# A change to a kernel

A Trainium2 kernel in Tile for eight cores. Each change is traced through the code before it is run; then its result is given, and at the end why.

## The kernel

This version passes the check below.

~~~python
import math
import numpy as np
import ml_dtypes
import concourse.bass as bass
import concourse.tile as tile
from concourse import mybir
BF = mybir.dt.bfloat16
F32 = mybir.dt.float32
I32 = mybir.dt.int32
AF = mybir.ActivationFunctionType
OP = mybir.AluOpType
AX = mybir.AxisListType
T = 1024
NB = 2
D = 256
def input_shard_spec():
    return {"L0_attn_x": (("core_a", "core_b", "hbm"), None, None)}
def _constants():
    f = np.zeros((128, 128 * (1 + 8 + 8 + 16) + 128), np.float32)
    ident = np.eye(128, dtype=np.float32)
    ns = np.zeros((128, 8, 128), np.float32)
    rb = np.zeros((128, 8, 128), np.float32)
    for i in range(8):
        for c in range(4):
            for d in range(16):
                ns[32 * c + d, i, 16 * i + d] = 1
                rb[16 * i + d, i, 32 * c + d] = 1
    ss = np.zeros((128, 4, 32), np.float32)
    sb = np.zeros((128, 4, 4, 128), np.float32)
    for g in range(4):
        for j in range(4):
            ss[32 * j + 16, g, 4 * g + j] = 1
            ss[32 * j + 16, g, 16 + 4 * g + j] = 1
            for q in range(4):
                sb[32 * q + 4 * g + j, q, g, 32 * j : 32 * j + 32] = 1
    return (
        np.concatenate(
            [ident, ns.reshape(128, -1), rb.reshape(128, -1), ss.reshape(128, -1), sb.reshape(128, -1)],
            axis=1,
        ).astype(ml_dtypes.bfloat16),
        ident,
    )
MIX = [[0, 1, 2, 3], [5, 0, 3, 6], [6, 7, 0, 1], [7, 2, 5, 0]]
BSIGN = np.array([[1, 1, 1, 1], [-1, 1, -1, 1], [-1, 1, 1, -1], [-1, -1, 1, 1]], np.float32)
def kernel(tc: tile.TileContext, ins: dict, outs: list) -> None:
    nc = tc.nc
    I = {k.replace("L0_", ""): v for k, v in ins.items()}
    x_in = I["attn_x"]
    out = outs[0]
    cb_np, id_np = _constants()
    cb_dram = nc.inline_tensor(cb_np, name="const_bf")
    id_dram = nc.inline_tensor(id_np, name="const_id")
    sg_dram = nc.inline_tensor(BSIGN, name="const_sign")
    from contextlib import ExitStack
    with ExitStack() as es:
        P1 = es.enter_context(tc.sbuf_pool(name="p1", bufs=1))
        P2 = es.enter_context(tc.sbuf_pool(name="p2", bufs=2))
        PP = es.enter_context(tc.sbuf_pool(name="pp", bufs=18))
        PB = es.enter_context(tc.tile_pool(name="big", bufs=3, space=bass.MemoryType.PSUM))
        PM = es.enter_context(tc.tile_pool(name="misc", bufs=2, space=bass.MemoryType.PSUM))
        DR = es.enter_context(tc.tile_pool(name="dram", bufs=2, space=bass.MemoryType.DRAM))
        def big():
            return PB.tile([128, 2, 512], F32, name="big")
        def misc():
            return PM.tile([128, 512], F32, name="misc")
        xtok = P1.tile([128, NB, 8, D], BF, name="xtok")
        for b in range(NB):
            for hf in range(2):
                (nc.sync if hf == 0 else nc.scalar).dma_start(
                    out=xtok[:, b, 4 * hf : 4 * hf + 4, :],
                    in_=x_in[b, 512 * hf : 512 * hf + 512, :].rearrange("(n p) c -> p n c", p=128),
                )
            if b == 0:
                const = P1.tile([128, cb_np.shape[1]], BF, name="const")
                nc.sync.dma_start(out=const[:], in_=cb_dram[:, :])
                wst = {}
                for m in ("k", "q", "v"):
                    wst[m] = P1.tile([128, 8, 64], BF, name="wst_" + m)
                    for hf in range(2):
                        (nc.scalar if hf == 0 else nc.gpsimd).dma_start(
                            out=wst[m][64 * hf : 64 * hf + 64, 0:4, :],
                            in_=I["attn_%sW" % m][:, :, :].rearrange("w d o -> d w o"),
                        )
                bst = P1.tile([4, 4, 64], BF, name="bst")
                for n, m in enumerate("qkvo"):
                    nc.gpsimd.dma_start(out=bst[:, n, :], in_=I["attn_%sb" % m][:, :])
                sgn = P1.tile([4, 4], F32, name="sgn")
                nc.gpsimd.dma_start(out=sgn[:], in_=sg_dram[:, :])
        ident = const[:, 0:128]
        o_ = 128
        NSEL = const[:, o_ : o_ + 1024].rearrange("p (i m) -> p i m", i=8)
        o_ += 1024
        RBC = const[:, o_ : o_ + 1024].rearrange("p (i m) -> p i m", i=8)
        o_ += 1024
        SSEL = const[:, o_ : o_ + 128].rearrange("p (g m) -> p g m", g=4)
        o_ += 128
        SBC = const[:, o_ : o_ + 2048].rearrange("p (q g m) -> p q g m", q=4, g=4)
        identf = P1.tile([128, 128], F32, name="identf")
        nc.sync.dma_start(out=identf[:], in_=id_dram[:, :])
        wq = P1.tile([128, 2, 4, 4, 32], BF, name="wq")
        wk = P1.tile([128, 2, 4, 4, 32], BF, name="wk")
        wv = P1.tile([128, 2, 4, 64], BF, name="wv")
        nc.gpsimd.memset(wk[:], 0.0)
        nc.gpsimd.memset(wq[:], 0.0)
        bl = P1.tile([4, 2, 4, 4, 32], BF, name="bl")
        nc.vector.memset(bl[:], 0.0)
        ones4 = P1.tile([4, 128], BF, name="ones4")
        nc.vector.memset(ones4[:], 1.0)
        V = [P1.tile([128, 8, 288], BF, name="V%d" % b) for b in range(NB)]
        for b in range(NB):
            nc.gpsimd.memset(V[b][:], 1.0)
        def build(m, dst, engs):
            nc.vector.tensor_scalar_mul(wst[m][:, 4:8, :], wst[m][:, 0:4, :], -1.0)
            n = 0
            for ci in range(4):
                h0 = 64 * (ci % 2)
                kc = ci // 2
                for co in range(4):
                    src = wst[m][h0 : h0 + 64, MIX[ci][co], :]
                    if m != "v":
                        s = src.rearrange("p (g d) -> p g d", g=4)
                        d = dst[h0 : h0 + 64, kc, :, co, 0:16]
                    else:
                        s = src
                        d = dst[h0 : h0 + 64, kc, co, :]
                    e = engs[n % len(engs)]
                    n += 1
                    if e is nc.scalar:
                        e.copy(d, s)
                    else:
                        e.tensor_copy(d, s)
        build("k", wk, [nc.vector, nc.scalar, nc.gpsimd])
        build("q", wq, [nc.vector, nc.scalar, nc.gpsimd])
        for co in range(4):
            nc.vector.tensor_scalar_mul(
                bl[:, :, :, co, 0:16],
                bst[:, 0:2, :].rearrange("p m (g d) -> p m g d", g=4),
                sgn[:, co : co + 1],
            )
        pb_ = misc()
        for m in range(2):
            for g in range(4):
                nc.tensor.matmul(
                    pb_[:, 4 * m + g : 4 * m + g + 1],
                    lhsT=bl[:, m, g, :, :].rearrange("p c d -> p (c d)"),
                    rhs=ones4[:, 0:1],
                    start=True,
                    stop=True,
                )
        bcol = P1.tile([128, 8], F32, name="bcol")
        nc.vector.tensor_copy(bcol[:], pb_[:, 0:8])
        blr = P1.tile([4, 2, 4, 64], BF, name="blr")
        for co in range(4):
            nc.vector.tensor_scalar_mul(blr[:, :, co, :], bst[:, 2:4, :], sgn[:, co : co + 1])
        pr_ = misc()
        nc.tensor.matmul(
            pr_[:], lhsT=ones4[:], rhs=blr[:].rearrange("p m c o -> p (m c o)"), start=True, stop=True
        )
        brow = P1.tile([128, 2, 256], F32, name="brow")
        nc.vector.tensor_copy(brow[:], pr_[:].rearrange("p (m o) -> p m o", m=2))
        xT = [P1.tile([128, 2, T], BF, name="xT%d" % b) for b in range(NB)]
        KT = [P1.tile([128, 4, T], BF, name="KT%d" % b) for b in range(NB)]
        QT = [P1.tile([128, 4, T], BF, name="QT%d" % b) for b in range(NB)]
        def xpose(b, hf, head):
            t = misc()
            tb = t[:].bitcast(BF).rearrange("p (k n) -> p k n", k=2)
            for i in range(4):
                for kc in range(2):
                    nc.tensor.transpose(
                        tb[:, kc, 128 * i : 128 * i + 128],
                        xtok[:, b, 4 * hf + i, 128 * kc : 128 * kc + 128],
                        ident,
                    )
            nc.vector.tensor_copy(xT[b][:, :, 512 * hf : 512 * hf + 512], tb)
        class Norm:
            pass
        def norm_begin(b, m, head):
            st = Norm()
            st.b, st.m, st.head = b, m, head
            st.qb = P1.tile([128, 8, 512], BF, name="qb")
            st.sq = P1.tile([128, 8, 512], BF, name="sq")
            st.w = wq if m == "q" else wk
            st.mi = 0 if m == "q" else 1
            return st
        def norm_proj(st, pair):
            t = big()
            for h in range(2):
                i = 2 * pair + h
                blk, g = i // 4, i % 4
                for kc in range(2):
                    nc.tensor.matmul(
                        t[:, h, :],
                        lhsT=st.w[:, kc, g, :, :].rearrange("p c d -> p (c d)"),
                        rhs=xT[st.b][:, kc, 512 * blk : 512 * blk + 512],
                        start=(kc == 0),
                        stop=(kc == 1),
                    )
            for h in range(2):
                i = 2 * pair + h
                g = i % 4
                col = bcol[:, 4 * st.mi + g : 4 * st.mi + g + 1]
                nc.vector.tensor_scalar_add(st.qb[:, i, :], t[:, h, :], col)
                if st.head:
                    nc.scalar.activation(st.sq[:, i, :], t[:, h, :], AF.Square, bias=col)
                else:
                    nc.gpsimd.tensor_tensor(st.sq[:, i, :], st.qb[:, i, :], st.qb[:, i, :], op=OP.mult)
        def newton(y, v, iters, pool, tag, last=None):
            sh = list(v.shape)
            vh = pool.tile(sh, F32, name=tag + "_vh")
            t = pool.tile(sh, F32, name=tag + "_t")
            nc.vector.tensor_scalar(
                y.bitcast(I32), v.bitcast(I32), -0.5, 1597463007.0, op0=OP.mult, op1=OP.add
            )
            nc.vector.tensor_scalar_mul(vh[:], v, -0.5)
            for k in range(iters):
                nc.vector.tensor_tensor(t[:], y, y, op=OP.mult)
                nc.vector.tensor_tensor(t[:], t[:], vh[:], op=OP.mult)
                dst = last if (last is not None and k == iters - 1) else y
                nc.vector.scalar_tensor_tensor(dst, t[:], 1.5, y, op0=OP.add, op1=OP.mult)
        def norm_sum(st):
            n2 = misc()
            for i in range(8):
                nc.tensor.matmul(n2[:], lhsT=NSEL[:, i, :], rhs=st.sq[:, i, :], start=(i == 0), stop=(i == 7))
            v = P1.tile([128, 512], F32, name="nv")
            y = P1.tile([128, 512], F32, name="ny")
            st.r = P1.tile([128, 512], BF, name="nr")
            nc.vector.tensor_scalar_add(v[:], n2[:], 1e-6)
            newton(y[:], v[:], 2, P1, "nn", last=st.r[:])
        def norm_mul(st, pair):
            t = big()
            dst = QT[st.b] if st.m == "q" else KT[st.b]
            for h in range(2):
                i = 2 * pair + h
                nc.tensor.matmul(t[:, h, :], lhsT=RBC[:, i, :], rhs=st.r[:], start=True, stop=True)
            for h in range(2):
                i = 2 * pair + h
                blk, g = i // 4, i % 4
                nc.vector.tensor_tensor(
                    dst[:, g, 512 * blk : 512 * blk + 512], st.qb[:, i, :], t[:, h, :], op=OP.mult
                )
        def vproj(b, pr):
            t = misc()
            for h in range(2):
                st = 2 * pr + h
                for kc in range(2):
                    nc.tensor.matmul(
                        t[:, 256 * h : 256 * h + 256],
                        lhsT=xT[b][:, kc, 128 * st : 128 * st + 128],
                        rhs=wv[:, kc, :, :].rearrange("p c o -> p (c o)"),
                        start=(kc == 0),
                        stop=(kc == 1),
                    )
            for h in range(2):
                st = 2 * pr + h
                nc.vector.tensor_tensor(
                    V[b][:, st, 0:272].rearrange("p (h d) -> p h d", d=17)[:, :, 0:16],
                    t[:, 256 * h : 256 * h + 256].rearrange("p (h d) -> p h d", d=16),
                    brow[:, 0, :].rearrange("p (h d) -> p h d", d=16),
                    op=OP.add,
                )
        def proj_pieces(b, head):
            ps = []
            ps.append(lambda: xpose(b, 0, head))
            ps.append(lambda: xpose(b, 1, head))
            for m in ("k", "q"):
                box = {}
                def beg(m=m, box=box):
                    box["s"] = norm_begin(b, m, head)
                    norm_proj(box["s"], 0)
                ps.append(beg)
                for pr in range(1, 4):
                    ps.append(lambda pr=pr, box=box: norm_proj(box["s"], pr))
                ps.append(lambda box=box: norm_sum(box["s"]))
                for pr in range(4):
                    ps.append(lambda pr=pr, box=box: norm_mul(box["s"], pr))
            for pr in range(4):
                ps.append(lambda pr=pr: vproj(b, pr))
            return ps
        pro = proj_pieces(0, True)
        for p in pro[:-4]:
            p()
        build("v", wv, [nc.gpsimd, nc.vector])
        for p in pro[-4:]:
            p()
        wo = P1.tile([128, 4, 256], BF, name="wo")
        wg = P1.tile([128, 2, 1536], BF, name="wg")
        wu = P1.tile([128, 2, 1536], BF, name="wu")
        wd = P1.tile([128, 12, 256], BF, name="wd")
        rw = P1.tile([128, 2, 16], F32, name="rw")
        cbias = P1.tile([128, 16], F32, name="cbias")
        def late_weights():
            ps = []
            def loads():
                nc.gpsimd.memset(wo[:], 0.0)
                ost = P1.tile([16, 4, 8, 64], BF, name="ost", tag="qb")
                for g in range(4):
                    nc.sync.dma_start(
                        out=ost[:, g, 0:4, :],
                        in_=I["attn_oW"][:, 16 * g : 16 * g + 16, :].rearrange("w d o -> d w o"),
                    )
                for kc in range(2):
                    for w, nm in ((wg, "gate"), (wu, "up")):
                        nc.sync.dma_start(
                            out=w[:, kc, 0:1024].rearrange("p (e h) -> p e h", e=16),
                            in_=I["ffn_%s_w" % nm][:, 128 * kc : 128 * kc + 128, :].rearrange("e p h -> p e h"),
                        )
                nc.sync.dma_start(
                    out=wd[:, 0:8, :],
                    in_=I["ffn_down_w"][:, :, :].rearrange("(k e) h c -> (e h) k c", e=2),
                )
                return ost
            box = {}
            def p0():
                box["ost"] = loads()
                sst = P1.tile([128, 3, 4, 256], BF, name="sst", tag="sq")
                nc.sync.dma_start(
                    out=sst[:, 0], in_=I["ffn_shared_gate_w"][:, :].rearrange("(n p) c -> p n c", p=128)
                )
                nc.sync.dma_start(
                    out=sst[:, 1], in_=I["ffn_shared_up_w"][:, :].rearrange("(n p) c -> p n c", p=128)
                )
                nc.sync.dma_start(
                    out=sst[:, 2].rearrange("p a c -> p (a c)").rearrange("p (n s) -> p n s", n=2),
                    in_=I["ffn_shared_down_w"][:, :].rearrange("(n p) s -> p n s", p=128),
                )
                rst = P1.tile([16, 256], BF, name="rst")
                nc.sync.dma_start(out=rst[:], in_=I["ffn_router_w"][:, :])
                cst = P1.tile([128, 16], BF, name="cst")
                nc.sync.dma_start(
                    out=cst[:], in_=I["ffn_correction_bias"][:].unsqueeze(0).partition_broadcast(128)
                    if False
                    else bass_bcast(I["ffn_correction_bias"], 128, 16)
                )
                box.update(sst=sst, rst=rst, cst=cst)
            ps.append(p0)
            def p1():
                ost = box["ost"]
                nc.gpsimd.tensor_scalar(ost[:, :, 4:8, :], ost[:, :, 0:4, :], -1.0, 0.0, op0=OP.mult, op1=OP.add)
                for ci in range(4):
                    for co in range(4):
                        nc.gpsimd.tensor_copy(
                            wo[32 * ci : 32 * ci + 16, :, 64 * co : 64 * co + 64], ost[:, :, MIX[ci][co], :]
                        )
                nc.gpsimd.tensor_copy(cbias[:], box["cst"][:])
            ps.append(p1)
            def tr(which, half):
                sst = box["sst"]
                t = misc()
                tb = t[:].bitcast(BF)
                if which < 2:
                    dst = (wg, wu)[which]
                    for kc in range(2):
                        for i in range(2):
                            n = 2 * half + i
                            nc.tensor.transpose(
                                tb[:, 256 * kc + 128 * i : 256 * kc + 128 * i + 128],
                                sst[:, which, n, 128 * kc : 128 * kc + 128],
                                ident,
                            )
                    nc.vector.tensor_copy(
                        dst[:, :, 1024 + 256 * half : 1024 + 256 * half + 256],
                        tb[:, 0:512].rearrange("p (k n) -> p k n", k=2),
                    )
                else:
                    src = sst[:, 2].rearrange("p a c -> p (a c)").rearrange("p (n s) -> p n s", n=2)
                    for i in range(2):
                        ch = 2 * half + i
                        for n in range(2):
                            nc.tensor.transpose(
                                tb[:, 256 * i + 128 * n : 256 * i + 128 * n + 128],
                                src[:, n, 128 * ch : 128 * ch + 128],
                                ident,
                            )
                    nc.vector.tensor_scalar_mul(
                        wd[:, 8 + 2 * half : 10 + 2 * half, :],
                        tb[:, 0:512].rearrange("p (k n) -> p k n", k=2),
                        0.5,
                    )
            for which in range(3):
                for half in range(2):
                    ps.append(lambda which=which, half=half: tr(which, half))
            def rt():
                t = misc()
                tb = t[:].bitcast(BF)
                for kc in range(2):
                    nc.tensor.transpose(
                        tb[:, 16 * kc : 16 * kc + 16], box["rst"][:, 128 * kc : 128 * kc + 128], ident[0:16, 0:16]
                    )
                nc.vector.tensor_copy(rw[:], tb[:, 0:32].rearrange("p (k e) -> p k e", k=2))
            ps.append(rt)
            return ps
        def bass_bcast(h, p, n):
            a = h[:]
            return bass.AP(tensor=a.tensor, offset=a.offset, ap=[[0, p], [1, n]])
        class Blk:
            pass
        def attn_units(b, t0, TB):
            nsc = 512 // TB
            U = 8 // nsc
            B = Blk()
            B.b, B.t0, B.TB = b, t0, TB
            B.P = {}
            B.O = P2.tile([128, 4, TB], BF, name="O")
            def unit(g, u):
                tl = [big(), big()]
                for s in range(nsc):
                    sc = nsc * u + s
                    for j in range(4):
                        nc.tensor.matmul(
                            tl[j // 2][:, j % 2, s * TB : (s + 1) * TB],
                            lhsT=KT[b][32 * j : 32 * j + 32, g, 128 * sc : 128 * sc + 128],
                            rhs=QT[b][32 * j : 32 * j + 32, g, t0 : t0 + TB],
                            start=True,
                            stop=True,
                        )
                for k in range(2):
                    p = PP.tile([128, 2, 512], BF, name="P")
                    nc.scalar.activation(p[:], tl[k][:], AF.Exp, scale=0.25)
                    B.P[(g, u, k)] = p
            def burst(g):
                av = misc()
                for sc in range(8):
                    u, s = sc // nsc, sc % nsc
                    for j in range(4):
                        h = 4 * j + g
                        nc.tensor.matmul(
                            av[32 * j : 32 * j + 32, 0:TB],
                            lhsT=V[b][:, sc, 17 * h : 17 * h + 32],
                            rhs=B.P[(g, u, j // 2)][:, j % 2, s * TB : (s + 1) * TB],
                            start=(sc == 0),
                            stop=(sc == 7),
                        )
                nc.vector.tensor_copy(B.O[:, g, :], av[:, 0:TB])
            B.units = [(g, u) for g in range(4) for u in range(U)]
            B.U = U
            B.unit, B.burst = unit, burst
            return B
        def post_pieces(B):
            b, t0, TB = B.b, B.t0, B.TB
            nq = TB // 128
            ps = []
            S = Blk()
            def sums():
                cs = misc()
                for q in range(nq):
                    for g in range(4):
                        nc.tensor.matmul(
                            cs[32 * q : 32 * q + 32, 0:128],
                            lhsT=SSEL[:, g, :],
                            rhs=B.O[:, g, 128 * q : 128 * q + 128],
                            start=(g == 0),
                            stop=(g == 3),
                        )
                S.rc = P2.tile([128, 128], BF, name="rc")
                with nc.allow_low_precision(reason="softmax denominators, used in bf16"):
                    nc.vector.reciprocal(S.rc[0 : 32 * nq, :], cs[0 : 32 * nq, 0:128])
                S.On = P1.tile([128, 4, TB], BF, name="On")
            ps.append(sums)
            def bc(g):
                t = misc()
                for q in range(nq):
                    nc.tensor.matmul(
                        t[:, 128 * q : 128 * q + 128],
                        lhsT=SBC[0 : 32 * nq, q, g, :],
                        rhs=S.rc[0 : 32 * nq, :],
                        start=True,
                        stop=True,
                    )
                nc.vector.tensor_tensor(S.On[:, g, :], B.O[:, g, :], t[:, 0:TB], op=OP.mult)
            for g in range(4):
                ps.append(lambda g=g: bc(g))
            def ln_stats(y, mv, i):
                st = P2.tile([128, 6], F32, name="bst6")
                nc.vector.bn_stats(st[:], y)
                nc.vector.bn_aggr(mv[:, i, :], st[:])
            def ln_rstd(mv, n, tag):
                v = P2.tile([128, n], F32, name=tag + "v")
                y = P2.tile([128, n], F32, name=tag + "y")
                nc.vector.tensor_scalar_add(v[:], mv[:, 0:n, 1], 1e-5)
                newton(y[:], v[:], 3, P2, tag)
                return y
            def oproj(pr):
                if pr == 0:
                    S.y = P1.tile([128, 4, 256], F32, name="y1", tag="qb")
                    S.mv = P2.tile([128, 4, 2], F32, name="mv1")
                n = min(2, nq)
                t = misc()
                for i in range(n):
                    tt = 2 * pr + i
                    xt = (t0 // 128) + tt
                    xb = P2.tile([128, 256], F32, name="xb")
                    nc.gpsimd.tensor_tensor(xb[:], xtok[:, b, xt, :], brow[:, 1, :], op=OP.add)
                    for g in range(4):
                        nc.tensor.matmul(
                            t[:, 256 * i : 256 * i + 256],
                            lhsT=S.On[:, g, 128 * tt : 128 * tt + 128],
                            rhs=wo[:, g, :],
                            start=(g == 0),
                            stop=(g == 3),
                        )
                    nc.vector.tensor_tensor(S.y[:, tt, :], t[:, 256 * i : 256 * i + 256], xb[:], op=OP.add)
                    ln_stats(S.y[:, tt, :], S.mv, tt)
            for pr in range(max(1, nq // 2)):
                ps.append(lambda pr=pr: oproj(pr))
            def ln1():
                S.x1 = P1.tile([128, 4, 256], F32, name="x1")
                r = ln_rstd(S.mv, nq, "l1")
                for tt in range(nq):
                    nc.vector.tensor_scalar(
                        S.x1[:, tt, :], S.y[:, tt, :], S.mv[:, tt, 0:1], r[:, tt : tt + 1],
                        op0=OP.subtract, op1=OP.mult,
                    )
            ps.append(ln1)
            FB = min(256, TB)
            for f in range(TB // FB):
                ps += ffn_pieces(S, b, t0 + f * FB, f * FB // 128, FB, ln_stats, ln_rstd)
            return ps
        blk_no = [0]
        def ffn_pieces(S, b, t0, tt0, FB, ln_stats, ln_rstd):
            nt = FB // 128
            nch = 512 // FB
            F = Blk()
            ps = []
            def xt():
                t = misc()
                for kc in range(2):
                    for i in range(nt):
                        nc.tensor.transpose(
                            t[:, FB * kc + 128 * i : FB * kc + 128 * i + 128],
                            S.x1[:, tt0 + i, 128 * kc : 128 * kc + 128],
                            identf[:],
                        )
                F.xb = P2.tile([128, 2, FB], BF, name="x1Tb")
                F.xf = P1.tile([128, 2, FB], F32, name="x1Tf", tag="ny")
                tv = t[:, 0 : 2 * FB].rearrange("p (k n) -> p k n", k=2)
                nc.vector.tensor_copy(F.xb[:], tv)
                nc.vector.tensor_copy(F.xf[:], tv)
                F.h = P2.tile([128, 12, FB], BF, name="h")
            ps.append(xt)
            def router():
                n = nt
                t = misc()
                for i in range(n):
                    for kc in range(2):
                        nc.tensor.matmul(
                            t[:, 16 * i : 16 * i + 16],
                            lhsT=F.xf[:, kc, 128 * i : 128 * i + 128],
                            rhs=rw[:, kc, :],
                            start=(kc == 0),
                            stop=(kc == 1),
                        )
                R = lambda nm, sh: P1.tile([128] + sh, F32, name="r_" + nm)
                G = nc.vector
                s = R("s", [n, 16])
                sb = R("sb", [n, 16])
                nc.scalar.activation(s[:].rearrange("p n e -> p (n e)"), t[:, 0 : 16 * n], AF.Exp, scale=-1.0)
                G.tensor_scalar_add(s[:], s[:], 1.0)
                G.reciprocal(s[:], s[:])
                G.tensor_tensor(sb[:], s[:], cbias[:].unsqueeze(1).to_broadcast([128, n, 16]), op=OP.add)
                q = sb[:].rearrange("p n (g e) -> p (n g) e", g=4)
                mx = R("mx", [4 * n, 2])
                sm = R("sm", [4 * n, 2])
                gs = R("gs", [4 * n])
                g2 = R("g2", [4 * n])
                G.tensor_tensor(mx[:], q[:, :, 0:2], q[:, :, 2:4], op=OP.max)
                G.tensor_tensor(sm[:], q[:, :, 0:2], q[:, :, 2:4], op=OP.add)
                G.tensor_tensor(gs[:], mx[:, :, 0], mx[:, :, 1], op=OP.add)
                G.tensor_tensor(g2[:], sm[:, :, 0], sm[:, :, 1], op=OP.max)
                G.tensor_tensor(gs[:], gs[:], g2[:], op=OP.max)
                gt = R("gt", [n, 4, 4])
                eq = R("eq", [n, 4, 4])
                gv = gs[:].rearrange("p (n g) -> p n g", g=4)
                other = gv.unsqueeze(2).to_broadcast([128, n, 4, 4])
                mine = gv.unsqueeze(3).to_broadcast([128, n, 4, 4])
                G.tensor_tensor(gt[:], other, mine, op=OP.is_gt)
                G.tensor_tensor(eq[:], other, mine, op=OP.is_equal)
                G.tensor_tensor(eq[:], eq[:], tri[:].unsqueeze(1).to_broadcast([128, n, 4, 4]), op=OP.mult)
                G.tensor_tensor(gt[:], gt[:], eq[:], op=OP.add)
                rk = R("rk", [n, 4])
                G.reduce_sum(rk[:], gt[:], axis=AX.X)
                G.tensor_scalar(rk[:], rk[:], 1.5, -1e30, op0=OP.is_gt, op1=OP.mult)
                mk = R("mk", [n, 16])
                G.tensor_tensor(
                    mk[:].rearrange("p n (g e) -> p n g e", g=4),
                    sb[:].rearrange("p n (g e) -> p n g e", g=4),
                    rk[:].unsqueeze(3).to_broadcast([128, n, 4, 4]),
                    op=OP.add,
                )
                t8 = R("t8", [n, 8])
                rep = R("rep", [n, 16])
                for i in range(n):
                    G.max(t8[:, i, :], mk[:, i, :])
                G.tensor_copy(t8[:, :, 4:8], t8[:, :, 0:4])
                for i in range(n):
                    G.match_replace(rep[:, i, :], t8[:, i, :], mk[:, i, :], 1e30)
                G.tensor_tensor(rep[:], rep[:], mk[:], op=OP.not_equal)
                G.tensor_tensor(s[:], s[:], rep[:], op=OP.mult)
                ws = R("ws", [n])
                G.reduce_sum(ws[:], s[:], axis=AX.X)
                G.tensor_scalar_add(ws[:], ws[:], 1e-20)
                G.reciprocal(ws[:], ws[:])
                G.tensor_scalar_mul(ws[:], ws[:], 0.5)
                G.tensor_tensor(s[:], s[:], ws[:].unsqueeze(2).to_broadcast([128, n, 16]), op=OP.mult)
                t2 = misc()
                for i in range(n):
                    nc.tensor.transpose(t2[0:16, 128 * i : 128 * i + 128], s[:, i, :], identf[:])
                ct = P2.tile([16, FB], BF, name="ct")
                G.tensor_copy(ct[:], t2[0:16, 0:FB])
                cd = DR.tile([16, 256], BF, name="cd")
                nc.sync.dma_start(out=cd[:, 0:FB], in_=ct[:])
                F.cb = P1.tile([128, 8, FB], BF, name="cb", tag="sq")
                a = cd[:, 0:FB]
                for e1 in range(2):
                    nc.sync.dma_start(
                        out=F.cb[64 * e1 : 64 * e1 + 64, :, :],
                        in_=bass.AP(
                            tensor=a.tensor, offset=a.offset + 256 * e1, ap=[[0, 64], [512, 8], [1, FB]]
                        ),
                    )
            ps.append(router)
            def chunk(c0):
                t = big()
                for half, w in ((0, wg), (1, wu)):
                    for i in range(nch):
                        c = c0 + i
                        for kc in range(2):
                            nc.tensor.matmul(
                                t[:, half, FB * i : FB * i + FB],
                                lhsT=w[:, kc, 128 * c : 128 * c + 128],
                                rhs=F.xb[:, kc, :],
                                start=(kc == 0),
                                stop=(kc == 1),
                            )
                th = P2.tile([128, 512], F32, name="th")
                a = P2.tile([128, 512], F32, name="a")
                nc.scalar.activation(th[:], t[:, 0, :], AF.Tanh, scale=0.5)
                nc.vector.scalar_tensor_tensor(a[:], th[:], 1.0, t[:, 0, :], op0=OP.add, op1=OP.mult)
                hv = F.h[:, c0 : c0 + nch, :].rearrange("p c n -> p (c n)")
                nc.vector.tensor_tensor(hv, a[:], t[:, 1, :], op=OP.mult)
                if c0 < 8:
                    nc.gpsimd.tensor_tensor(
                        hv, hv, F.cb[:, c0 : c0 + nch, :].rearrange("p c n -> p (c n)"), op=OP.mult
                    )
            for c0 in list(range(8, 12, nch)) + list(range(0, 8, nch)):
                ps.append(lambda c0=c0: chunk(c0))
            def down():
                t = misc()
                F.y = P1.tile([128, 2, 256], F32, name="y2", tag="nv")
                F.mv = P2.tile([128, 2, 2], F32, name="mv2")
                order = list(range(8, 12)) + list(range(8))
                for i in range(nt):
                    for n, c in enumerate(order):
                        nc.tensor.matmul(
                            t[:, 256 * i : 256 * i + 256],
                            lhsT=F.h[:, c, 128 * i : 128 * i + 128],
                            rhs=wd[:, c, :],
                            start=(n == 0),
                            stop=(n == 11),
                        )
                    nc.vector.tensor_tensor(
                        F.y[:, i, :], t[:, 256 * i : 256 * i + 256], S.x1[:, tt0 + i, :], op=OP.add
                    )
                    ln_stats(F.y[:, i, :], F.mv, i)
            ps.append(down)
            def fin():
                r = ln_rstd(F.mv, nt, "l2")
                o = P2.tile([128, nt, 256], BF, name="o")
                for i in range(nt):
                    nc.vector.tensor_scalar(
                        o[:, i, :], F.y[:, i, :], F.mv[:, i, 0:1], r[:, i : i + 1],
                        op0=OP.subtract, op1=OP.mult,
                    )
                every = DR.tile([128, 8, nt * 256], BF, name="every")
                with tc.collective(replica_groups=[list(range(8))], shared_outs=[every[:]], sems=1) as cc:
                    (recv,) = cc.sems
                    inc = cc.remote_dma_broadcast_einops(
                        every[:], o[:].rearrange("p n c -> p (n c)"), remote_sem=recv, repeat="R p f -> S p R f"
                    )
                    cc.wait_inc(recv, 16, acquire=[every[:]])
                dst = out[:, :, :].rearrange("(r b) t c -> b r t c", b=2)[b]
                for i in range(nt):
                    nc.sync.dma_start(
                        out=dst[:, t0 + 128 * i : t0 + 128 * i + 128, :].rearrange("r p c -> p r c"),
                        in_=every[:].rearrange("p r (n c) -> p r n c", n=nt)[:, :, i, :],
                    )
            ps.append(fin)
            return ps
        tri = P1.tile([128, 4, 4], F32, name="tri")
        nc.gpsimd.memset(tri[:], 0.0)
        for i in range(1, 4):
            nc.gpsimd.memset(tri[:, i, 0:i], 1.0)
        blocks = [(0, 0, 512), (0, 512, 512), (1, 0, 512), (1, 512, 512)]
        pend = late_weights() + proj_pieces(1, False)
        i1 = len(pend)
        prevB = None
        carry = None
        for (b, t0, TB) in blocks:
            if b == 1 and not getattr(nc, "_x", None):
                pass
            B = attn_units(b, t0, TB)
            if b == 1 or True:
                pass
            n = len(B.units)
            done = 0
            for k, (g, u) in enumerate(B.units):
                B.unit(g, u)
                if u == min(1, B.U - 1):
                    if g > 0:
                        B.burst(g - 1)
                    elif carry is not None:
                        carry.burst(3)
                        pend = post_pieces(carry) + pend
                        carry = None
                want = math.ceil(len(pend) * 1.0 / max(1, n - k - 1)) if pend else 0
                if carry is None:
                    for _ in range(want):
                        if pend:
                            pend.pop(0)()
            while pend:
                pend.pop(0)()
            carry = B
        carry.burst(3)
        for p in post_pieces(carry):
            p()
~~~

## The check

Each version is built for the chip and then run in the instruction-level simulator with its race detector on. The run must end, and the outputs must be finite and agree with the reference within bounds. A version can fail by a data race, a semaphore race, a deadlock, NaN or inf, wrong values, a read of memory that it has not written, or a refusal by the build. The simulator fills memory that was never written with NaN and refuses most reads of bytes that still belong to an earlier tile. Tile gives a tile its slot at its first write; tiles of one tag take their slots in the order in which the code first writes them, while other ready work may be reordered; a deadlock over slots is found when the kernel is built.

## Change 1, to the kernel above

~~~diff
--- before.py
+++ after.py
@@ -55,7 +55,7 @@
     with ExitStack() as es:
         P1 = es.enter_context(tc.sbuf_pool(name="p1", bufs=1))
         P2 = es.enter_context(tc.sbuf_pool(name="p2", bufs=2))
-        PP = es.enter_context(tc.sbuf_pool(name="pp", bufs=18))
+        PP = es.enter_context(tc.sbuf_pool(name="pp", bufs=16))
         PB = es.enter_context(tc.tile_pool(name="big", bufs=3, space=bass.MemoryType.PSUM))
         PM = es.enter_context(tc.tile_pool(name="misc", bufs=2, space=bass.MemoryType.PSUM))
         DR = es.enter_context(tc.tile_pool(name="dram", bufs=2, space=bass.MemoryType.DRAM))
@@ -64,28 +64,42 @@
         def misc():
             return PM.tile([128, 512], F32, name="misc")
         xtok = P1.tile([128, NB, 8, D], BF, name="xtok")
-        for b in range(NB):
-            for hf in range(2):
-                (nc.sync if hf == 0 else nc.scalar).dma_start(
-                    out=xtok[:, b, 4 * hf : 4 * hf + 4, :],
-                    in_=x_in[b, 512 * hf : 512 * hf + 512, :].rearrange("(n p) c -> p n c", p=128),
-                )
-            if b == 0:
-                const = P1.tile([128, cb_np.shape[1]], BF, name="const")
-                nc.sync.dma_start(out=const[:], in_=cb_dram[:, :])
-                wst = {}
-                for m in ("k", "q", "v"):
-                    wst[m] = P1.tile([128, 8, 64], BF, name="wst_" + m)
-                    for hf in range(2):
-                        (nc.scalar if hf == 0 else nc.gpsimd).dma_start(
-                            out=wst[m][64 * hf : 64 * hf + 64, 0:4, :],
-                            in_=I["attn_%sW" % m][:, :, :].rearrange("w d o -> d w o"),
-                        )
-                bst = P1.tile([4, 4, 64], BF, name="bst")
-                for n, m in enumerate("qkvo"):
-                    nc.gpsimd.dma_start(out=bst[:, n, :], in_=I["attn_%sb" % m][:, :])
-                sgn = P1.tile([4, 4], F32, name="sgn")
-                nc.gpsimd.dma_start(out=sgn[:], in_=sg_dram[:, :])
+        def load_x(b, hf, eng):
+            eng.dma_start(
+                out=xtok[:, b, 4 * hf : 4 * hf + 4, :],
+                in_=x_in[b, 512 * hf : 512 * hf + 512, :].rearrange("(n p) c -> p n c", p=128),
+            )
+        wst = {}
+        for m in ("k", "q", "v"):
+            wst[m] = P1.tile([128, 8, 64], BF, name="wst_" + m)
+        bst = P1.tile([4, 4, 64], BF, name="bst")
+        sgn = P1.tile([4, 4], F32, name="sgn")
+        const = P1.tile([128, cb_np.shape[1]], BF, name="const")
+        identf = P1.tile([128, 128], F32, name="identf")
+        def load_w(m, hf, eng):
+            eng.dma_start(
+                out=wst[m][64 * hf : 64 * hf + 64, 0:4, :],
+                in_=I["attn_%sW" % m][:, :, :].rearrange("w d o -> d w o"),
+            )
+        load_x(0, 0, nc.sync)
+        load_w("k", 0, nc.scalar)
+        load_w("k", 1, nc.scalar)
+        nc.sync.dma_start(out=const[:, 0:128], in_=cb_dram[:, 0:128])
+        load_x(0, 1, nc.sync)
+        load_w("q", 0, nc.scalar)
+        load_w("q", 1, nc.scalar)
+        for n, m in enumerate("qkvo"):
+            nc.sync.dma_start(out=bst[:, n, :], in_=I["attn_%sb" % m][:, :])
+        nc.scalar.dma_start(out=sgn[:], in_=sg_dram[:, :])
+        nc.sync.dma_start(out=const[:, 128:2176], in_=cb_dram[:, 128:2176])
+        load_w("v", 0, nc.scalar)
+        load_w("v", 1, nc.scalar)
+        nc.sync.dma_start(out=const[:, 2176:], in_=cb_dram[:, 2176:])
+        nc.sync.dma_start(out=identf[:], in_=id_dram[:, :])
+        load_x(1, 0, nc.sync)
+        load_x(1, 1, nc.sync)
+        epsc = P1.tile([128, 1], F32, name="epsc")
+        nc.vector.memset(epsc[:], 1e-6)
         ident = const[:, 0:128]
         o_ = 128
         NSEL = const[:, o_ : o_ + 1024].rearrange("p (i m) -> p i m", i=8)
@@ -95,8 +109,6 @@
         SSEL = const[:, o_ : o_ + 128].rearrange("p (g m) -> p g m", g=4)
         o_ += 128
         SBC = const[:, o_ : o_ + 2048].rearrange("p (q g m) -> p q g m", q=4, g=4)
-        identf = P1.tile([128, 128], F32, name="identf")
-        nc.sync.dma_start(out=identf[:], in_=id_dram[:, :])
         wq = P1.tile([128, 2, 4, 4, 32], BF, name="wq")
         wk = P1.tile([128, 2, 4, 4, 32], BF, name="wk")
         wv = P1.tile([128, 2, 4, 64], BF, name="wv")
@@ -107,8 +119,6 @@
         ones4 = P1.tile([4, 128], BF, name="ones4")
         nc.vector.memset(ones4[:], 1.0)
         V = [P1.tile([128, 8, 288], BF, name="V%d" % b) for b in range(NB)]
-        for b in range(NB):
-            nc.gpsimd.memset(V[b][:], 1.0)
         def build(m, dst, engs):
             nc.vector.tensor_scalar_mul(wst[m][:, 4:8, :], wst[m][:, 0:4, :], -1.0)
             n = 0
@@ -131,6 +141,8 @@
                         e.tensor_copy(d, s)
         build("k", wk, [nc.vector, nc.scalar, nc.gpsimd])
         build("q", wq, [nc.vector, nc.scalar, nc.gpsimd])
+        for b in range(NB):
+            nc.gpsimd.memset(V[b][:], 1.0)
         for co in range(4):
             nc.vector.tensor_scalar_mul(
                 bl[:, :, :, co, 0:16],
@@ -174,36 +186,39 @@
             nc.vector.tensor_copy(xT[b][:, :, 512 * hf : 512 * hf + 512], tb)
         class Norm:
             pass
-        def norm_begin(b, m, head):
+        def combo(st, i):
+            g = 2 * st.gp + i // 4
+            return g, "kq"[(i // 2) % 2], i % 2
+        def norm_begin(b, gp, head):
             st = Norm()
-            st.b, st.m, st.head = b, m, head
+            st.b, st.gp, st.head = b, gp, head
             st.qb = P1.tile([128, 8, 512], BF, name="qb")
             st.sq = P1.tile([128, 8, 512], BF, name="sq")
-            st.w = wq if m == "q" else wk
-            st.mi = 0 if m == "q" else 1
             return st
         def norm_proj(st, pair):
             t = big()
             for h in range(2):
-                i = 2 * pair + h
-                blk, g = i // 4, i % 4
+                g, m, blk = combo(st, 2 * pair + h)
+                w = wk if m == "k" else wq
                 for kc in range(2):
                     nc.tensor.matmul(
                         t[:, h, :],
-                        lhsT=st.w[:, kc, g, :, :].rearrange("p c d -> p (c d)"),
+                        lhsT=w[:, kc, g, :, :].rearrange("p c d -> p (c d)"),
                         rhs=xT[st.b][:, kc, 512 * blk : 512 * blk + 512],
                         start=(kc == 0),
                         stop=(kc == 1),
                     )
-            for h in range(2):
-                i = 2 * pair + h
-                g = i % 4
-                col = bcol[:, 4 * st.mi + g : 4 * st.mi + g + 1]
-                nc.vector.tensor_scalar_add(st.qb[:, i, :], t[:, h, :], col)
-                if st.head:
-                    nc.scalar.activation(st.sq[:, i, :], t[:, h, :], AF.Square, bias=col)
-                else:
-                    nc.gpsimd.tensor_tensor(st.sq[:, i, :], st.qb[:, i, :], st.qb[:, i, :], op=OP.mult)
+            g, m, blk = combo(st, 2 * pair)
+            mi = 1 if m == "k" else 0
+            col = bcol[:, 4 * mi + g : 4 * mi + g + 1]
+            qv = st.qb[:, 2 * pair : 2 * pair + 2, :]
+            sv = st.sq[:, 2 * pair : 2 * pair + 2, :]
+            if st.head:
+                nc.scalar.activation(qv, t[:], AF.Identity, bias=col)
+                nc.vector.tensor_tensor(sv, qv, qv, op=OP.mult)
+            else:
+                nc.vector.tensor_scalar_add(qv, t[:], col)
+                nc.gpsimd.tensor_tensor(sv, qv, qv, op=OP.mult)
         def newton(y, v, iters, pool, tag, last=None):
             sh = list(v.shape)
             vh = pool.tile(sh, F32, name=tag + "_vh")
@@ -221,23 +236,23 @@
             n2 = misc()
             for i in range(8):
                 nc.tensor.matmul(n2[:], lhsT=NSEL[:, i, :], rhs=st.sq[:, i, :], start=(i == 0), stop=(i == 7))
-            v = P1.tile([128, 512], F32, name="nv")
             y = P1.tile([128, 512], F32, name="ny")
             st.r = P1.tile([128, 512], BF, name="nr")
-            nc.vector.tensor_scalar_add(v[:], n2[:], 1e-6)
-            newton(y[:], v[:], 2, P1, "nn", last=st.r[:])
+            nc.scalar.activation(y[:], n2[:], AF.Ln, bias=epsc[:])
+            nc.scalar.activation(st.r[:], y[:], AF.Exp, scale=-0.5)
         def norm_mul(st, pair):
             t = big()
-            dst = QT[st.b] if st.m == "q" else KT[st.b]
             for h in range(2):
                 i = 2 * pair + h
                 nc.tensor.matmul(t[:, h, :], lhsT=RBC[:, i, :], rhs=st.r[:], start=True, stop=True)
-            for h in range(2):
-                i = 2 * pair + h
-                blk, g = i // 4, i % 4
-                nc.vector.tensor_tensor(
-                    dst[:, g, 512 * blk : 512 * blk + 512], st.qb[:, i, :], t[:, h, :], op=OP.mult
-                )
+            g, m, blk = combo(st, 2 * pair)
+            dst = KT[st.b] if m == "k" else QT[st.b]
+            nc.vector.tensor_tensor(
+                dst[:, g, :],
+                st.qb[:, 2 * pair : 2 * pair + 2, :].rearrange("p a n -> p (a n)"),
+                t[:].rearrange("p a n -> p (a n)"),
+                op=OP.mult,
+            )
         def vproj(b, pr):
             t = misc()
             for h in range(2):
@@ -258,30 +273,33 @@
                     brow[:, 0, :].rearrange("p (h d) -> p h d", d=16),
                     op=OP.add,
                 )
-        def proj_pieces(b, head):
+        def norm_pieces(b, gp, head):
             ps = []
-            ps.append(lambda: xpose(b, 0, head))
-            ps.append(lambda: xpose(b, 1, head))
-            for m in ("k", "q"):
-                box = {}
-                def beg(m=m, box=box):
-                    box["s"] = norm_begin(b, m, head)
-                    norm_proj(box["s"], 0)
-                ps.append(beg)
-                for pr in range(1, 4):
-                    ps.append(lambda pr=pr, box=box: norm_proj(box["s"], pr))
-                ps.append(lambda box=box: norm_sum(box["s"]))
-                for pr in range(4):
-                    ps.append(lambda pr=pr, box=box: norm_mul(box["s"], pr))
+            box = {}
+            def beg():
+                box["s"] = norm_begin(b, gp, head)
+                norm_proj(box["s"], 0)
+            ps.append(beg)
+            for pr in range(1, 4):
+                ps.append(lambda pr=pr: norm_proj(box["s"], pr))
+            ps.append(lambda: norm_sum(box["s"]))
             for pr in range(4):
-                ps.append(lambda pr=pr: vproj(b, pr))
+                ps.append(lambda pr=pr: norm_mul(box["s"], pr))
             return ps
-        pro = proj_pieces(0, True)
-        for p in pro[:-4]:
+        def v_pieces(b):
+            return [lambda pr=pr: vproj(b, pr) for pr in range(4)]
+        xpose(0, 0, True)
+        xpose(0, 1, True)
+        for p in norm_pieces(0, 0, True):
             p()
-        build("v", wv, [nc.gpsimd, nc.vector])
-        for p in pro[-4:]:
-            p()
+        early = [lambda: build("v", wv, [nc.gpsimd])] + v_pieces(0) + norm_pieces(0, 1, False)
+        def proj_b1():
+            return (
+                [lambda: xpose(1, 0, False), lambda: xpose(1, 1, False)]
+                + norm_pieces(1, 0, False)
+                + v_pieces(1)
+                + norm_pieces(1, 1, False)
+            )
         wo = P1.tile([128, 4, 256], BF, name="wo")
         wg = P1.tile([128, 2, 1536], BF, name="wg")
         wu = P1.tile([128, 2, 1536], BF, name="wu")
@@ -481,7 +499,7 @@
                 return y
             def oproj(pr):
                 if pr == 0:
-                    S.y = P1.tile([128, 4, 256], F32, name="y1", tag="qb")
+                    S.y = P1.tile([128, nq, 256], F32, name="y1")
                     S.mv = P2.tile([128, 4, 2], F32, name="mv1")
                 n = min(2, nq)
                 t = misc()
@@ -503,7 +521,7 @@
             for pr in range(max(1, nq // 2)):
                 ps.append(lambda pr=pr: oproj(pr))
             def ln1():
-                S.x1 = P1.tile([128, 4, 256], F32, name="x1")
+                S.x1 = P2.tile([128, nq, 256], F32, name="x1")
                 r = ln_rstd(S.mv, nq, "l1")
                 for tt in range(nq):
                     nc.vector.tensor_scalar(
@@ -531,7 +549,7 @@
                             identf[:],
                         )
                 F.xb = P2.tile([128, 2, FB], BF, name="x1Tb")
-                F.xf = P1.tile([128, 2, FB], F32, name="x1Tf", tag="ny")
+                F.xf = P1.tile([128, 2, FB], F32, name="x1Tf")
                 tv = t[:, 0 : 2 * FB].rearrange("p (k n) -> p k n", k=2)
                 nc.vector.tensor_copy(F.xb[:], tv)
                 nc.vector.tensor_copy(F.xf[:], tv)
@@ -608,7 +626,7 @@
                 G.tensor_copy(ct[:], t2[0:16, 0:FB])
                 cd = DR.tile([16, 256], BF, name="cd")
                 nc.sync.dma_start(out=cd[:, 0:FB], in_=ct[:])
-                F.cb = P1.tile([128, 8, FB], BF, name="cb", tag="sq")
+                F.cb = P1.tile([128, 8, FB], BF, name="cb")
                 a = cd[:, 0:FB]
                 for e1 in range(2):
                     nc.sync.dma_start(
@@ -645,7 +663,7 @@
                 ps.append(lambda c0=c0: chunk(c0))
             def down():
                 t = misc()
-                F.y = P1.tile([128, 2, 256], F32, name="y2", tag="nv")
+                F.y = P1.tile([128, 2, 256], F32, name="y2")
                 F.mv = P2.tile([128, 2, 2], F32, name="mv2")
                 order = list(range(8, 12)) + list(range(8))
                 for i in range(nt):
@@ -689,19 +707,13 @@
         nc.gpsimd.memset(tri[:], 0.0)
         for i in range(1, 4):
             nc.gpsimd.memset(tri[:, i, 0:i], 1.0)
-        blocks = [(0, 0, 512), (0, 512, 512), (1, 0, 512), (1, 512, 512)]
-        pend = late_weights() + proj_pieces(1, False)
-        i1 = len(pend)
-        prevB = None
+        blocks = [(b, t0, 256) for b in range(NB) for t0 in range(0, T, 256)]
         carry = None
-        for (b, t0, TB) in blocks:
-            if b == 1 and not getattr(nc, "_x", None):
-                pass
+        pend = early + late_weights()
+        slow = proj_b1()
+        for bi, (b, t0, TB) in enumerate(blocks):
             B = attn_units(b, t0, TB)
-            if b == 1 or True:
-                pass
             n = len(B.units)
-            done = 0
             for k, (g, u) in enumerate(B.units):
                 B.unit(g, u)
                 if u == min(1, B.U - 1):
@@ -709,16 +721,22 @@
                         B.burst(g - 1)
                     elif carry is not None:
                         carry.burst(3)
-                        pend = post_pieces(carry) + pend
+                        pend = post_pieces(carry)
                         carry = None
-                want = math.ceil(len(pend) * 1.0 / max(1, n - k - 1)) if pend else 0
-                if carry is None:
-                    for _ in range(want):
-                        if pend:
-                            pend.pop(0)()
-            while pend:
-                pend.pop(0)()
+                if carry is not None:
+                    continue
+                left = n - k - 1
+                if bi == 0 and len(pend) > 7:
+                    left = max(1, left - n // 2)
+                for _ in range(math.ceil(len(pend) / max(1, left))):
+                    if pend:
+                        pend.pop(0)()
+                if bi in (1, 2, 3) and slow:
+                    for _ in range(math.ceil(len(slow) / max(1, (3 - bi) * n + n - k - 2))):
+                        if slow:
+                            slow.pop(0)()
+            assert not pend and not (bi == 3 and slow)
             carry = B
         carry.burst(3)
-        for p in post_pieces(carry):
+        for p in pend + post_pieces(carry):
             p()
~~~

### Trace

1. The diff in order.
 - `PP` goes from 18 to 16 slots.
 - Input loads are reordered onto sync and scalar queues; `const` is loaded in three column slices; `identf` moves up; `epsc` [128,1] is new.
 - The `V` memsets move after `build("q")`.
 - `combo`, `norm_begin`, `norm_proj`, `norm_sum` and `norm_mul` process K and Q of two g values per pass; the newton of the norm becomes Ln and Exp.
 - `proj_pieces` splits into `norm_pieces`, `v_pieces`, `early`, `proj_b1`.
 - `y1`, `x1Tf`, `cb`, `y2` lose shared tags; `x1` moves to `P2`.
 - Blocks become eight with TB=256; the issue loop is rewritten, with an assert.

2. Loads. `const` width is 128·33+128 = 4352. The slices 0:128, 128:2176 and 2176: cover it, and NSEL plus RBC end at 128+2048 = 2176. All four (b, hf) parts of `xtok` and all six halves of `wst` are loaded. A DMA that casts must be issued from GpSimd, says the Trainium skill, and the biases leave gpsimd for sync. Does that introduce a cast? `bst` is BF; the dtype of `attn_qb` is not printed. The old code loaded `attn_kW`, `x_in`, `ffn_router_w` and `ffn_correction_bias` into BF tiles through scalar or sync, so those inputs are BF; nothing printed sets the biases apart. `sgn` is F32 from an F32 constant. A small residue of doubt remains here.

3. `V` memset. The first `vproj` sits in `early`, issued after both memsets. Reads reach column 17·15+32 = 287 of 288, all preset to 1.0.

4. Index mapping. With gp=0: i=0,1 are (g0,k,blk0/1), i=2,3 (g0,q), i=4,5 (g1,k), i=6,7 (g1,q). So a pair shares g and m, and `col` may serve both halves. `bst` order is q,k, hence `mi = 1 if m == "k"` picks columns 4..7 of `bcol`, correct. NSEL sends index i, row d to row 16i+d; RBC sends that row back for the same i, so the permutation is consistent. `dst[:, g, :]` is 1024 wide, and qb's pair is 2·512 in blk order. Passes gp=0 and 1 fill g 0..3.

5. New operands. `nc.scalar.activation(qv, t[:], AF.Identity, bias=col)` reads two PSUM banks, like the Exp over `tl[k][:]`, and writes SBUF. `norm_mul` has one PSUM input (`t`) and one SBUF input, which VectorE allows. The gpsimd square touches only `qv` and `sv` in SBUF. `build("v", wv, [nc.gpsimd])` copies SBUF to SBUF.

6. Norm values. `y = Ln(n2 + epsc)`, `r = Exp(-0.5 y)` equals (n2+1e-6)^-0.5. `epsc` is memset before. Every one of the 128 rows 16i+d gets a nonnegative sum, so the Ln argument is at least about 1e-6. The Trainium skill gives an error budget of 400 ULP for exp, far below the bf16 rounding of `nr`. No inf source appears.

7. Block 0 issue. nsc=2, U=4, n=16. `early` is 1+4+9=14, `late_weights` is 9, so 23. k=0: left 15-8=7, pops 4 (19). k=1: left 6, pops 4 (15). k=2: left 5, pops 3 (12). k=3: left 4, pops 3 (9). k=4: left 3, pops 3 (6). From k=5 one each, empty at k=10. Is K for g=2 ready for unit (2,0) at k=8? Fourteen pieces are popped by k=3, so yes. `burst(0)` at k=5 follows all `vproj`. Units k=0..7 need g=0,1, done before the loop.

8. Blocks 1 to 7. At k=0 carry stands, so the loop continues. At k=1 `carry.burst(3)` runs and `pend = post_pieces(carry)`; the discarded list is empty. Pieces: 1+4+1+1 and 2+6+2 for the FFN = 17. At k=14 left is 1, which empties any rest, so the assert on `pend` holds. `slow` has 2+9+4+9=24; the divisor at bi=1, k=1 is 32+13=45, one per unit: 15 leave in block 1 and the other 9 in block 2. It is gone before block 4 first reads `KT[1]`.

9. Slots. P tiles: 8 per g. At u=1 of g, 8+4=12 are out when `burst(g-1)` is issued, under 16; across blocks the same at `carry.burst(3)`. `qb` order: norm(0,0), norm(0,1), `ost`, norm(1,0), norm(1,1); `ost`'s last reader p1 is issued in block 0. `sq` likewise: `sst`, read by `tr` in block 0, precedes norm(1,0). Could interleaved `slow` and `pend` pieces cross on single-slot tags? `y1`, `x1Tf`, `cb`, `y2` now have their own, and `ny`, `nr` belong only to norms. No cycle is found. `O` and `x1` have two slots; their readers finish in the following block.

10. TB=256 in the attention. `unit` writes columns s·256 of bank j%2 of `tl[j//2]`, so row tile j has its own bank; the Trainium skill names two row tiles in one bank as a collision, and this layout avoids it. The s=1 `start=True` clears bits only, and s=0 is a completed group. `burst` keeps j in separate 32-partition quadrants, so its open groups are independent. `sums` fills rows 0..63 of `cs`; `reciprocal` and `SBC[0:64]` read only those. `On` is fully written per g at width 256.

11. Post pieces. `S.y` and `x1` are [128,2,256]; tt is 0,1; `S.mv` is read at 0:2. `f` runs once, tt0=0, FB=256, nt=2 as before. `fin` still runs eight times with the same shapes and `t0` values 0,256,512,768 per b, covering all of `out`.

12. Space. The old total is taken as fitting. Removed: `On` 2048, `O` 2·2048, `nv`, `nn_vh`, `nn_t` 6144, PP 4096, old `x1` 4096: 20480. Added: `y1` 2048, `x1Tf` 2048, `cb` 4096, `y2` 2048, new `x1` 2·2048, `epsc` one padded slot: 14336 plus some 32 bytes. The change lowers use by about 6 KB. PSUM stays 6+2 banks.

13. Weighing. The riskiest new access is block 0 running attention while g=2,3 of `KT`/`QT` are still being produced; the pop count of step 7 closes it, since the fourteenth piece is issued at k=3, ahead of k=8. The unseen bias dtype is the only loose end. The forecast is a pass.

Verdict before the run: it passes the check (chance of passing: 88 in 100).

### Result

The version passed the check.

## Why change 1 passed

A near version deadlocked:

~~~text
concourse.bass_interp.DeadlockException: Deadlock detected!
Tile xb_2330 (needed by I-2331, InstTensorTensor from kernel.py::510) is waiting for a slot of tag 'xb' (without tag= or offset=, a tile's tag is its name) of pool 'p2' (bufs=2); all of that tag's slots are held by xb_1613, xb_1623.
Tile y1_1610 (needed by I-1619, InstTensorTensor from kernel.py::519) is waiting for a slot of tag 'qb' of pool 'p1' (bufs=1); all of that tag's slots are held by qb_1482.
If the tiles on a line above must be live at the same time, raise bufs= for their tag or give some of them another tag.
[cut]
~~~

From that version to this one (the hunks that bear on the fault; 4 others are left out):

~~~diff
--- before.py
+++ after.py
@@ -500,5 +500,5 @@
             def oproj(pr):
                 if pr == 0:
-                    S.y = P1.tile([128, 4, 256], F32, name="y1", tag="qb")
+                    S.y = P1.tile([128, nq, 256], F32, name="y1")
                     S.mv = P2.tile([128, 4, 2], F32, name="mv1")
                 n = min(2, nq)
@@ -710,14 +710,9 @@
         blocks = [(b, t0, 256) for b in range(NB) for t0 in range(0, T, 256)]
         carry = None
-        pend = []
+        pend = early + late_weights()
+        slow = proj_b1()
         for bi, (b, t0, TB) in enumerate(blocks):
             B = attn_units(b, t0, TB)
-            if bi == 0:
-                pend = early
-                late = late_weights() + proj_b1()
-            if bi == 1:
-                pend = pend + late
             n = len(B.units)
-            lim = [n, 3 * n][bi == 1]
             for k, (g, u) in enumerate(B.units):
                 B.unit(g, u)
@@ -727,15 +722,19 @@
                     elif carry is not None:
                         carry.burst(3)
-                        pend = post_pieces(carry) + pend
+                        pend = post_pieces(carry)
                         carry = None
+                if carry is not None:
+                    continue
                 left = n - k - 1
-                if bi == 0:
+                if bi == 0 and len(pend) > 7:
                     left = max(1, left - n // 2)
-                if bi in (1, 2):
-                    left += n * (3 - bi) * 0.7
-                want = math.ceil(len(pend) / max(1, left)) if carry is None else 0
-                for _ in range(want):
+                for _ in range(math.ceil(len(pend) / max(1, left))):
                     if pend:
                         pend.pop(0)()
+                if bi in (1, 2, 3) and slow:
+                    for _ in range(math.ceil(len(slow) / max(1, (3 - bi) * n + n - k - 2))):
+                        if slow:
+                            slow.pop(0)()
+            assert not pend and not (bi == 3 and slow)
             carry = B
         carry.burst(3)
~~~

The easiest place to break was the one-slot tag `qb`. A norm of batch 1 holds `qb` from its first `norm_proj`, which makes the first write, to its last `norm_mul`, while post pieces of the previous block are issued between its pieces: `slow` gives one piece per unit, `pend` the rest. What keeps this right is `S.y = P1.tile([128, nq, 256], F32, name="y1")`, which no longer has `tag="qb"`.

The near version kept that tag. Recounting its loop, `early` is empty by k=6 of block 0. Block 1 then has 17 + 33 = 50 pieces and pops 29: the 17 post pieces, 9 late pieces, and `xpose`, `xpose`, `beg`. So `qb` is held with only its first projection issued. In block 2 `pend = post_pieces(carry) + pend` puts `oproj` ahead of the remaining `norm_proj`, `norm_sum` and `norm_mul`. The message agrees: `y1_1610` waits for `qb_1482`, and `xb_2330` for the two held `xb`. The norm's later pieces could not go first: the next `norm_proj` takes a `big` tile that comes in code order after those of the `chunk` pieces, and these wait for `x1` and so for `y1`. The printed part of the message does not list that wait.

The first kernel also had `tag="qb"` and the prepend; `while pend:` emptied the list in each block, so no norm was half issued. The rule comes from the message and Tile's slot order.

On a chip. No chip run of this version is shown, and a pass in the simulator leaves that open.

The trace in hindsight. The forecast was right. Step 9 decided it: it asked whether interleaved `slow` and `pend` pieces cross on single-slot tags, and closed it because `y1` and the others have their own. Steps 7 and 8 support it; their counts hold on recount (14 pieces popped by k=3, 17 post pieces, 15 then 9 of the 24 slow pieces), as do the 20480 and 14336 bytes of step 12. The result settles step 2's open doubt: the biases load through the sync queue without a refusal. That doubt rested on input dtypes that are not printed.

To carry over. When two streams of work are interleaved or one is put ahead of another, list each one-slot tag that both use and check whether one stream can hold its slot half finished while the other, issued next, needs it.
